# A change to a kernel

A Trainium2 kernel in raw Bass. Each change is traced through the code before it is run; then its result is given, and at the end why.

## The inputs

The reference program's inputs, by name, type and shape:

~~~text
x: float32 [3125, 256]
src: int32 [50000]
dst: int32 [50000]
edge_weight: float32 [50000]
L0_gnn_weight1: float32 [64, 256]
L0_gnn_weight2: float32 [64, 256]
L0_gnn_gamma: float32 [256]
L0_gnn_beta: float32 [256]
L0_ffn_W_gat: float32 [256, 16]
L0_ffn_att_src: float32 [4, 4]
L0_ffn_att_dst: float32 [4, 4]
L0_ffn_b_gat: float32 [16]
L0_ffn_ln_gamma: float32 [16]
L0_ffn_ln_beta: float32 [16]
L0_ffn_W1: float32 [4, 256, 512]
L0_ffn_b1: float32 [4, 512]
L0_ffn_W2: float32 [4, 512, 256]
L0_ffn_b2: float32 [4, 256]
L0_ffn_edge_index: int32 [2, 32768]
L1_gnn_W_qkv: float32 [256, 768]
L1_gnn_b_qkv: float32 [768]
L1_gnn_W_out: float32 [256, 256]
L1_gnn_b_out: float32 [256]
L1_ffn_gate_w: float32 [256, 16]
L1_ffn_gate_b: float32 [16]
L1_ffn_w1: float32 [16, 256, 512]
L1_ffn_b1: float32 [16, 512]
L1_ffn_w2: float32 [16, 512, 256]
L1_ffn_b2: float32 [16, 256]
L1_ffn_gamma: float32 [256]
L1_ffn_beta: float32 [256]
~~~

## The kernel

This version passes the check below. Parts that the changes do not touch are left out, as marked.

~~~python
from contextlib import ExitStack
import concourse.bass as bass
from concourse import mybir
F32 = mybir.dt.float32
BF16 = mybir.dt.bfloat16
I32 = mybir.dt.int32
ALU = mybir.AluOpType
ACT = mybir.ActivationFunctionType
AX = mybir.AxisListType.X
P = 128
N = 3125
D = 256
NT = -(-N // P)
NP = NT * P
TAIL_ROWS = N - (NT - 1) * P
GT = 5
NG = NT // GT
# ... lines 18 to 20 left out
NH = 32
# ... lines 22 to 31 left out
GI = 16
NGI = NI // GI
IU = 112
NU = 4 * IU
# ... lines 36 to 42 left out
DB = 70
# ... lines 44 to 46 left out
class Count:
    def __init__(self, eng, sem):
        self.eng, self.sem, self.base, self.n, self.start = eng, sem, 0, 0, 0
    def inc(self, ins):
        ins.then_inc(self.sem, 1)
        self.n += 1
    def wait(self):
        if not (isinstance(self.base, int) and self.base + self.n == 0):
            self.eng.wait_ge(self.sem, self.base + self.n)
    def seq(self, ins):
        self.inc(ins)
        self.wait()
    def at(self, i, per):
        if isinstance(i, int) and i == 0:
            self.start = self.base + self.n
        self.base, self.n, self.per = self.start + i * per, 0, per
    def end(self, trips):
        assert self.n == self.per, f"passes count {self.n}, said {self.per}"
        self.base, self.n = self.start + trips * self.per, 0
def loop(eng, trips, body):
    body(0)
    if trips > 1:
        with eng.Fori(1, trips) as i:
            body(i)
def zero(i):
    return isinstance(i, int) and i == 0
def row(tile, t):
    return tile[:, bass.ds(t, 1), :].rearrange("p a d -> p (a d)")
def table_rows(tab):
    return tab.rearrange("(t p) f -> p t f", p=P)
def kernel_body(nc, x, src, dst, edge_weight, g0_w1, g0_w2, g0_gamma, g0_beta, f0_wgat,
# ... lines 78 to 85 left out
    def phase():
# ... lines 87 to 94 left out
        def sb(name, shape, dt=F32):
            return ctx.enter_context(nc.sbuf_tensor(name + tag, shape, dt))
        def ps(name, shape, dt=F32):
            return ctx.enter_context(nc.psum_tensor(name + tag, shape, dt))
        def sem(name):
            own_sems.append(nc.alloc_semaphore(name=name + tag))
            return own_sems[-1]
        return ctx, sb, ps, sem
    def keep_sb(ctx, name, shape, dt=F32):
        return ctx.enter_context(nc.sbuf_tensor(name, shape, dt))
    ticks = {}
    def hold(eng, sem, value):
        if isinstance(value, int):
            eng.wait_ge(sem, value)
        else:
            name = str(eng.engine)
            if name not in ticks:
                ticks[name] = top.enter_context(nc.semaphore("tick_" + name.split(".")[-1]))
            eng.wait_ge(sem, value)
            eng.sem_inc(ticks[name], 1)
    with top:
        weights_in = top.enter_context(nc.semaphore("weights_in"))
        X = keep_sb(top, "X", [P, NT, D])
        ident = keep_sb(top, "ident", [P, P])
# ... lines 119 to 123 left out
        eps_col = keep_sb(top, "eps_col", [P, 1])
# ... lines 125 to 137 left out
        def start_phase():
            ctx, sb, ps, sem = phase()
            with ctx:
# ... lines 141 to 143 left out
                with nc.Block() as block:
                    @block.gpsimd
                    def _(pool):
                        nc.gpsimd.iota(ii[:, :], pattern=[[1, P]], base=0, channel_multiplier=0).then_inc(iotas, 1)
                        nc.gpsimd.iota(ip[:, :], pattern=[[0, 1]], base=0, channel_multiplier=1).then_inc(iotas, 1)
                    @block.sync
                    def _(sp):
                        sp.dma_start(X[:, 0:NT - 1, :], table_rows(x[0:(NT - 1) * P, :])).then_inc(x_in, 16)
                        sp.wait_ge(cleared, 1)
                        sp.dma_start(X[0:TAIL_ROWS, NT - 1, :], x[(NT - 1) * P:N, :]).then_inc(x_in, 16)
                        sp.wait_ge(x_in, 32)
                    @block.vector
                    def _(dve):
                        c = Count(dve, made)
                        v.memset(X[:, NT - 1, :], 0.0).then_inc(cleared, 1)
# ... lines 159 to 165 left out
        def items_phase(srcI, dlI, wI, tile_row, key_rows, nbrU, dlN, tile_u, goal_rows):
            ctx, sb, ps, sem = phase()
            with ctx:
# ... lines 169 to 187 left out
                psS, psT = ps("psS", [P, 512]), ps("psT", [P, 512])
# ... lines 189 to 196 left out
                with nc.Block() as block:
                    @block.gpsimd
                    def _(pool):
                        nc.gpsimd.iota(ip4i[:, :], pattern=[[IB, 4]], base=0, channel_multiplier=1).then_inc(iotas, 1)
                        nc.gpsimd.iota(rowi[:, :], pattern=[[1, NI]], base=0, channel_multiplier=0).then_inc(iotas, 1)
                        nc.gpsimd.iota(odd[:, :], pattern=[[0, 1]], base=0, channel_multiplier=1).then_inc(iotas, 1)
                        nc.gpsimd.iota(ip4ui[:, :], pattern=[[IU, 4]], base=0, channel_multiplier=1).then_inc(iotas, 1)
                        nc.gpsimd.iota(rowui[:, :], pattern=[[1, NU]], base=0, channel_multiplier=0).then_inc(iotas, 1)
                    @block.sync
                    def _(sp):
                        sp.wait_ge(padded, 1)
                        for o, dr in ((raw[0], dst), (raw[1], src), (rawf[2], edge_weight)):
                            sp.dma_start(o[:, 0:3, :], dr[0:3 * P * P].rearrange("(k p e) -> p k e", p=P, e=P)).then_inc(e_in, 16)
                            sp.dma_start(o[0:F3, 3, :], dr[3 * P * P:FULL * P].rearrange("(p e) -> p e", e=P)).then_inc(e_in, 16)
                            sp.dma_start(o[F3:F3 + 1, 3, 0:REST], dr[FULL * P:E1].unsqueeze(0)).then_inc(e_in, 16)
# ... lines 212 to 214 left out
                        for n in range(2):
                            at = n * (NU * P + 1)
                            sp.dma_start(goal_rows[at:at + 1].unsqueeze(0), edge[:, n:n + 1]).then_inc(k_out, 16)
# ... lines 218 to 221 left out
                    def _(dve):
# ... lines 223 to 229 left out
                        dve.sem_inc(padded, 1)
# ... lines 231 to 245 left out
                        dve.sem_inc(below_t, 1)
# ... lines 247 to 253 left out
                        for k in range(4):
                            c.inc(v.tensor_scalar(spread[:, k, :], ident[:, 0:IB], tp[:, k:k + 1], None, ALU.mult))
                        c.wait()
                        dve.sem_inc(spread_s, 1)
                        dve.wait_ge(tiles_s, 1)
                        c.inc(v.tensor_copy(tile_row[:, :], psT[:, 0:NI]))
                        c.seq(v.tensor_copy(tile_f[:, :], psT[:, 0:NI]))
                        c.seq(v.tensor_tensor(chunk_f[:, :], rowf[:, :], tile_f[:, :], ALU.subtract))
                        for k in range(4):
                            c.inc(v.tensor_scalar(pick[:, k, :], chunk_f[:, :], pc[:, k:k + 1], None, ALU.is_equal))
                        c.wait()
                        dve.sem_inc(picks, 1)
# ... lines 266 to 270 left out
                        c.wait()
# ... lines 272 to 275 left out
                        for k in range(4):
                            c.inc(v.tensor_scalar(spread2[:, k, :], ident[:, 0:IU], tp2[:, k:k + 1], None, ALU.mult))
                        c.wait()
                        dve.sem_inc(units_s, 1)
# ... lines 280 to 285 left out
                        c.wait()
                        dve.sem_inc(picks_u, 1)
                        dve.wait_ge(keys_s, 1)
                        c.seq(v.tensor_copy(keyS[:, :, :].rearrange("p k e -> p (k e)"), psK[:, :]))
                        dve.sem_inc(keys_s, 1)
                        dve.wait_ge(units, 1)
                        c.seq(v.scalar_tensor_tensor(dlN[:, 0:NU], tile_2[:, :], float(P), psI[0][:, 0:NU], ALU.mult, ALU.subtract))
                        c.inc(v.tensor_scalar(own[:, :], dlN[:, 0:NU], 0.0, None, ALU.is_le))
                        c.inc(v.tensor_scalar(rowu[:, :], rowu[:, :], 1.0, None, ALU.add))
                        c.wait()
# ... lines 296 to 298 left out
                        c.seq(v.tensor_tensor(goal[:, :], goal[:, :], rowu[:, :], ALU.subtract))
                        dve.sem_inc(goals, 1)
# ... lines 301 to 304 left out
                    def _(pe):
# ... lines 306 to 309 left out
                        for k in range(4):
                            ins = nc.tensor.matmul(psT[:, k * IB:(k + 1) * IB], ones[0:IB, :], spread[0:IB, k, :], start=True, stop=True)
# ... lines 312 to 315 left out
                                ins = nc.tensor.matmul(psI[n][:, 0:NI], rawf[n][:, k, :], pick[:, k, :], start=(k == 0), stop=(k == 3))
                        ins.then_inc(items_s, 1)
                        for b in range(4):
                            for k in range(4):
                                ins = nc.tensor.matmul(psK[:, b * P:(b + 1) * P], pick[:, k, b * IB:(b + 1) * IB], rawf[1][:, k, :], start=(k == 0), stop=(k == 3))
                        ins.then_inc(keys_s, 1)
                        pe.wait_ge(units_s, 1)
                        for k in range(4):
                            ins = nc.tensor.matmul(psU[:, k * IU:(k + 1) * IU], ones[0:IU, :], spread2[0:IU, k, :], start=True, stop=True)
                        ins.then_inc(tiles_u, 1)
                        pe.wait_ge(picks_u, 1)
                        for n in range(2):
                            for k in range(4):
                                ins = nc.tensor.matmul(psI[n][:, 0:NU], rawf[n][:, k, :], pick2[:, k, :], start=(k == 0), stop=(k == 3))
                        ins.then_inc(units, 1)
                        pe.wait_ge(goals, 1)
# ... lines 332 to 364 stand in the diff
                        if project:
# ... lines 366 to 472 stand in the diff
                onelo, onehi = sb("onelo", [P, 2, J, P], BF16), sb("onehi", [P, 2, J, NH], BF16)
                zerob = sb("zerob", [P, P], BF16)
                psC = ps("psC", [P, NH])
                built, used, counted, chain = sem("built"), sem("used"), sem("counted"), sem("chain")
                trips = columns // J // 2
                with nc.Block() as block:
                    @block.vector
                    def _(dve):
                        v.memset(zerob[:, :], 0.0).then_inc(chain, 1)
                        dve.wait_ge(chain, 1)
                        def body(i):
                            for s in range(2):
                                cols = bass.ds((i * 2 + s) * J, J)
                                if not zero(i):
                                    hold(dve, used, (i - 1) * 2 + s + 1)
# ... lines 488 to 491 left out
                        loop(dve, trips, body)
# ... lines 493 to 496 left out
                    def _(pe):
                        pe.wait_ge(chain, 1)
                        nc.tensor.matmul(psC[:, :], zerob[:, :], zerob[:, 0:NH], start=True, stop=False)
                        with pe.Fori(0, trips) as i:
# ... lines 501 to 506 left out
        def prefix_block(counts, first, end, endrow, none_row, firstrow=None):
            ctx, sb, ps, sem = phase()
            with ctx:
                psI, psT = ps("psI", [P, 512]), ps("psTot", [P, 512])
                tot, scan, t1 = sb("tot", [P, NH]), sb("scan", [P, NH]), sb("t1", [P, NH])
                summed, chain = sem("summed"), sem("chain")
                with nc.Block() as block:
                    @block.tensor
                    def _(pe):
                        nc.tensor.matmul(psI[:, 0:NH], upper[:, :], counts[:, :], start=True, stop=True)
                        nc.tensor.matmul(psT[:, 0:NH], ones[:, :], counts[:, :], start=True, stop=True).then_inc(summed, 1)
                    @block.vector
                    def _(dve):
                        c = Count(dve, chain)
                        dve.wait_ge(summed, 1)
                        c.seq(v.tensor_copy(tot[:, :], psT[:, 0:NH]))
                        c.seq(v.tensor_tensor_scan(scan[:, :], ones[:, 0:NH], tot[:, :], 0.0, ALU.mult, ALU.add))
                        c.seq(v.tensor_tensor(scan[:, :], scan[:, :], tot[:, :], ALU.subtract))
                        c.seq(v.tensor_tensor(end[:, :], scan[:, :], psI[:, 0:NH], ALU.add))
                        c.seq(v.tensor_tensor(first[:, :], end[:, :], counts[:, :], ALU.subtract))
# ... lines 527 to 529 left out
                        if firstrow is not None:
                            c.seq(v.tensor_scalar(tot[:, :], iota_free[:, 0:NH], float(P), float(none_row), ALU.mult, ALU.add))
                            c.seq(v.tensor_scalar(tot[:, :], tot[:, :], iota_part[:, 0:1], None, ALU.add))
                            c.seq(v.tensor_tensor(scan[:, :], first[:, :], tot[:, :], ALU.subtract))
                            c.seq(v.tensor_tensor(scan[:, :], scan[:, :], t1[:, :], ALU.mult))
                            c.seq(v.tensor_tensor(firstrow[:, :], scan[:, 0:NT], tot[:, 0:NT], ALU.add))
        def run_flags(dve, c, dstf, nextf, NJ, keep, pen, cont, tmp):
            c.seq(v.memset(keep[:, 0:1], 0.0))
            c.seq(v.tensor_tensor(keep[:, 1:NJ], dstf[:, 1:NJ], dstf[:, 0:NJ - 1], ALU.is_equal))
            c.seq(v.tensor_scalar(pen[:, :], keep[:, :], 1.0, BIG, ALU.subtract, ALU.mult))
            c.seq(v.tensor_tensor(tmp[:, 0:1], dstf[:, NJ - 1:NJ], nextf[:, :], ALU.is_equal))
            c.seq(v.scalar_tensor_tensor(cont[:, :], dstf[:, NJ - 1:NJ], 1.0, tmp[:, 0:1], ALU.add, ALU.mult))
            c.seq(v.tensor_scalar(cont[:, :], cont[:, :], 1.0, None, ALU.subtract))
        def sort_phase(E, T, J, key_dram, payloads, keys_dram, table, endrow, none_row, firstrow=None):
            W = 1 + len(payloads)
            outer, osb, _, osem = phase()
            with outer:
                B = -(-T // P)
                TB = T // B
# ... lines 549 to 554 left out
                def load_block():
                    ctx, sb, ps, sem = phase()
                    with ctx:
                        raw = [sb(f"raw{n}", [P, B, P], I32) for n in range(W)]
                        rawf = [sb(f"rawf{n}", [P, B, P]) for n in range(W)]
                        psT = ps("psT", [P, 2, 512])
                        cleared, r_in, floats, turned, copied, k_out = (sem(n) for n in ("cleared", "r_in", "floats", "turned", "copied", "k_out"))
                        n_in, drained = [0], sem("drained")
                        with nc.Block() as block:
                            @block.sync
                            def _(sp):
                                if full < T:
                                    sp.wait_ge(cleared, 1)
                                for n, dr in enumerate([key_dram] + payloads):
                                    for b in range(B):
                                        whole = min(TB, full - b * TB)
                                        o = raw[n] if dr.dtype == I32 else raw[n][:, :, :].bitcast(F32)
                                        sp.dma_start(o[0:whole, b, :], dr[b * TB * P:(b * TB + whole) * P].rearrange("(t e) -> t e", e=P)).then_inc(r_in, 16)
                                        n_in[0] += 16
                                    if rest:
                                        sp.dma_start(o[full % TB:full % TB + 1, full // TB, 0:rest], dr[full * P:E].unsqueeze(0)).then_inc(r_in, 16)
# ... lines 576 to 580 left out
                            def _(dve):
                                c = Count(dve, copied)
                                if full < T:
# ... lines 584 to 586 left out
                                    c.wait()
                                    dve.sem_inc(cleared, 1)
                                dve.wait_ge(r_in, n_in[0])
                                for n, dr in enumerate([key_dram] + payloads):
                                    i0 = raw[n][0:TB, :, :] if dr.dtype == I32 else raw[n][:, :, :].bitcast(F32)[0:TB, :, :]
                                    c.inc(v.tensor_copy(rawf[n][0:TB, :, :], i0))
                                c.wait()
                                dve.sem_inc(floats, 1)
                                m = 0
                                for n, dr in enumerate([key_dram] + payloads):
                                    for b in range(B):
                                        m += 1
                                        dve.wait_ge(turned, m)
                                        o = pay[:, b * TB:(b + 1) * TB, n]
                                        if dr.dtype == I32:
                                            o = o.bitcast(I32)
                                        if n == 0:
                                            c.inc(v.tensor_copy(key[:, b * TB:(b + 1) * TB], psT[:, m % 2, 0:TB]))
                                        c.seq(v.tensor_copy(o, psT[:, m % 2, 0:TB]))
                                        dve.sem_inc(drained, 1)
# ... lines 607 to 614 left out
                            def _(pe):
                                pe.wait_ge(floats, 1)
                                m = 0
                                for n in range(W):
                                    for b in range(B):
# ... lines 620 to 622 left out
                                        nc.tensor.transpose(psT[:, m % 2, 0:TB], rawf[n][0:TB, b, :], ident[0:TB, 0:TB]).then_inc(turned, 1)
                def place_block():
                    ctx, sb, ps, sem = phase()
                    with ctx:
# ... lines 627 to 631 left out
                        grown, base, resets = sb("grown", [P, NH, J + 1]), sb("base", [P, NH, J + 1]), sb("resets", [P, NH, J + 1])
# ... lines 633 to 638 left out
                        psT = ps("psT", [P, 2, 1024], BF16)
                        kb_in = [sem("kb_in0"), sem("kb_in1")]
                        moved = [sem("moved0"), sem("moved1")]
                        built, turned, lows, splits, histed, looked, selected, placed, chain = (
                            sem(n) for n in ("built", "turned", "lows", "splits", "histed", "looked", "selected", "placed", "chain"))
# ... lines 644 to 648 left out
                        with nc.Block() as block:
                            @block.sync
                            def _(sp):
                                def body(i):
                                    for s in range(2):
                                        if not zero(i):
                                            hold(sp, placed, 2 * i + s - 1)
                                        sp.dma_start(kb[:, s, :, :].rearrange("p j e -> p (j e)"),
                                                     keys_dram[bass.ds((2 * i + s) * J * P, J * P)].partition_broadcast(P)).then_inc(kb_in[s], 16)
                                loop(sp, trips, body)
# ... lines 659 to 712 left out
                            def _(pe):
# ... lines 714 to 726 left out
                                def body(i):
                                    for s in range(2):
# ... lines 729 to 735 left out
                                        for u in range(J):
                                            hf, at = u // (J // 2), u % (J // 2)
# ... lines 738 to 770 left out
        def reload_phase(table, NJ, fields, keep, pen, cont):
            ctx, sb, ps, sem = phase()
            with ctx:
# ... lines 774 to 778 left out
                with nc.Block() as block:
                    @block.sync
                    def _(sp):
                        grid = table.rearrange("(p j) w -> p j w", j=NJ)
                        sp.dma_start(rows_in[:, :, :], grid).then_inc(r_in, 16)
                        sp.wait_ge(cleared, 1)
                        sp.dma_start(nexti[0:P - 1, :], grid[1:P, 0, 0:1], allow_slow_non_contiguous=True).then_inc(r_in, 16)
                    @block.vector
                    def _(dve):
# ... lines 788 to 793 left out
                        for n, tile in fields:
                            i0 = rows_in[:, :, n] if tile.dtype == I32 else rows_in[:, :, n].bitcast(F32)
# ... lines 796 to 798 left out
        def gnn0_phase(srcI, dlI, wI, tile_row, key_rows, XN, tile_u, goal_rows):
            ctx, sb, ps, sem = phase()
            with ctx:
# ... lines 802 to 813 left out
                spot = sb("spot", [P, 2, GI], I32)
# ... lines 815 to 822 left out
                with nc.Block() as block:
# ... lines 824 to 843 left out
                    def _(dve):
# ... lines 845 to 855 left out
                        def body(b):
                            c.at(b, 2 * 2)
                            for s in range(2):
# ... lines 859 to 864 left out
                                for u in range(GI):
                                    at = bass.ds(m * GI + u, 1)
# ... lines 867 to 977 left out
        def gnn0_dense():
            ctx, sb, ps, sem = phase()
            with ctx:
# ... lines 981 to 989 left out
                psA, psT = ps("psA", [P, 2, 512]), ps("psT", [P, 2, 512])
# ... lines 991 to 993 left out
                added, turned, columns = sem("added"), sem("turned"), sem("columns")
# ... lines 995 to 998 left out
                with nc.Block() as block:
# ... lines 1000 to 1085 left out
                    def _(act):
# ... lines 1087 to 1102 left out
                        def body(g):
                            if not zero(g):
                                hold(act, mm2, g * GT)
                            for m in range(2):
                                ins = a.activation(tt[:, m, :], O1T[:, m, bass.ds(g * GT * P, GT * P)], ACT.Tanh,
                                                   bias=bia[:, m:m + 1], scale=scl[:, m:m + 1])
                            ins.then_inc(tanhs, 1)
                        loop(act, NG, body)
        def merge_phase(H, F, tails, cont, endrow, table, agg, self_score=None, self_rows=None, eps=None):
# ... lines 1112 to 1130 left out
                    def _(sp):
                        sp.wait_ge(z_ready, 1)
                        sp.dma_start(table[table.shape[0] - 1:table.shape[0], :], zrow[:, :]).then_inc(z_stored, 16)
                    @block.gpsimd
                    def _(pool):
                        pool.wait_ge(z_stored, 16)
                        for t in range(NT):
                            pool.indirect_dma_start(out=own[:, t, :], out_offset=None, in_=table,
                                                    in_offset=bass.IndirectOffsetOnAxis(ap=endrow[:, t:t + 1], axis=0)).then_inc(own_in, 16)
# ... lines 1140 to 1236 left out
                    def _(act):
                        act.wait_ge(targ, 1)
                        a.activation(tw[:, :], tw[:, :], ACT.Exp).then_inc(texp, 1)
                        act.wait_ge(warg, 1)
                        n = 2 + n_self
                        a.activation(wts[:, 0:n, :, :].rearrange("p n t h -> p (n t h)"), wts[:, 0:n, :, :].rearrange("p n t h -> p (n t h)"), ACT.Exp).then_inc(wexp, 1)
# ... lines 1243 to 1248 left out
        def gat_phase(HG, self_score, XNT, b1T, tails):
            H, F, W = 4, 16, 24
            ctx, sb, ps, sem = phase()
            with ctx:
# ... lines 1253 to 1257 left out
                att_in, chain, cleared, blank, stored, moved = (sem(n) for n in ("att_in", "chain", "cleared", "blank", "stored", "moved"))
# ... lines 1259 to 1280 left out
                    def _(pe):
                        pe.wait_ge(b1_in, 16)
                        nc.tensor.transpose(psB[:, 0:E0 * FC0], b1r[:, :], ident[0:E0 * FC0, 0:E0 * FC0]).then_inc(b1_turned, 1)
                    @block.scalar
                    def _(act):
                        act.wait_ge(b1_turned, 1)
                        a.copy(b1T[:, :], psB[:, 0:E0 * FC0]).then_inc(b1_out, 1)
                    @block.gpsimd
                    def _(pool):
                        pool.wait_ge(blank, 16)
                        pool.wait_ge(chain, 4)
                        for t in range(NT):
                            pool.indirect_dma_start(out=adst_tab, out_offset=bass.IndirectOffsetOnAxis(ap=first2[:, t:t + 1], axis=0),
                                                    in_=HG[:, t, F + H:W], in_offset=None).then_inc(moved, 16)
                        pool.wait_ge(moved, 16 * NT)
            ctx, sb, ps, sem = phase()
            with ctx:
# ... lines 1298 to 1309 left out
                w_in, y_stored = [sem("w_in0"), sem("w_in1")], [sem("y_stored0"), sem("y_stored1")]
                hidden, acted, rows_out, rows_read = (sem(n) for n in ("hidden", "acted", "rows_out", "rows_read"))
                staged, spread, args, exps, states, stored, chain = (sem(n) for n in ("staged", "spread", "args", "exps", "states", "stored", "chain"))
                with nc.Block() as block:
# ... lines 1314 to 1398 left out
                    def _(act):
                        def gelu(n):
                            if n >= 2:
                                act.wait_ge(rows_out, (n - 1) * GT)
                            for f in range(FC0):
                                act.wait_ge(hidden, n * FC0 + f + 1)
                                a.activation(hT[:, n % 2, f, :].rearrange("p (a c) -> p a c", a=2), psH[f % 2][:, :, 0:HN], ACT.Gelu,
                                             bias=b1T[:, n // NG * FC0 + f:n // NG * FC0 + f + 1]).then_inc(acted, 1)
                        runs = disp_tab.rearrange("(p j) f -> p j f", j=DB)
                        pieces = [runs[:, b * J1:(b + 1) * J1, :] for b in range(DB // J1)]
# ... lines 1409 to 1451 left out
                got, chain = [sem(f"got{g}") for g in range(NG)], sem("chain")
# ... lines 1453 to 1455 left out
                    def _(sp):
                        load_biases(sp)
                        for g in range(NG):
                            for e in range(E0):
                                sp.dma_start(Y[:, e, g * GT:(g + 1) * GT, :], table_rows(ye_tab[e])[:, g * GT:(g + 1) * GT, :]).then_inc(got[g], 16)
# ... lines 1461 to 1473 left out
        def router_phase(agg, SC):
            F = 16
            ctx, sb, ps, sem = phase()
            with ctx:
                prm = sb("prm", [P, 3, F])
                mu, var, sq = sb("mu", [P, NT]), sb("var", [P, NT]), sb("sq", [P, NT, F])
                prm_in, vars_, rooted, chain = sem("prm_in"), sem("vars"), sem("rooted"), sem("chain")
                with nc.Block() as block:
                    @block.sync
                    def _(sp):
                        for n, dr in enumerate((f0_bgat, f0_lng, f0_lnb)):
                            sp.dma_start(prm[:, n, :], dr.partition_broadcast(P)).then_inc(prm_in, 16)
# ... lines 1486 to 1507 left out
                    def _(act):
                        act.wait_ge(vars_, 1)
                        a.activation(var[:, :], var[:, :], ACT.Sqrt, bias=eps_col[:, :], scale=1.0 / F).then_inc(rooted, 1)
# ... lines 1511 to 1544 left out
                    def _(act):
                        act.wait_ge(arg, 1)
                        a.activation(e2[:, :], e2[:, :], ACT.Exp).then_inc(exped, 1)
        def second_biases(block, sb, ps, sem, E, G, b2, acc, act_last=None):
            b2s, gS, gT = sb("b2s", [E, D]), sb("gS", [P, GT, E]), sb("gT", [E, GT, P])
            psG, psA = ps("psG", [P, 2, 512]), ps("psA", [P, 2, 512])
            b2_in, gs, turned, gts, biased, added = (sem(n) for n in ("b2_in", "gs", "turned", "gts", "biased", "added"))
# ... lines 1552 to 1589 left out
        E3, FF3 = f1_w1.shape[0], f1_w1.shape[2]
        FC3 = FF3 // P
# ... lines 1592 to 1601 left out
                    def _(act):
                        for k in range(2):
                            act.dma_start(W1r[:, k, :, :], f1_w1[:, k * P:(k + 1) * P, :].rearrange("e p f -> p e f")).then_inc(weights_in, 16)
                        for f in range(FC3):
                            act.dma_start(W2r[:, f, :, :], f1_w2[:, f * P:(f + 1) * P, :].rearrange("e p d -> p e d")).then_inc(weights_in, 16)
# ... lines 1607 to 1616 left out
                chain, marked, summed, placed, moved = (sem(n) for n in ("chain", "marked", "summed", "placed", "moved"))
# ... lines 1618 to 1623 left out
                    def _(sp):
                        sp.dma_start(b1r[:, :], f1_b1.rearrange("e (c p) -> (e c) p", p=P)).then_inc(b1_in, 16)
                    @block.scalar
                    def _(act):
                        act.wait_ge(b1_turned, 1)
                        a.copy(b1T[:, :], psB[:, 0:E * FC3]).then_inc(b1_out, 1)
                    @block.tensor
                    def _(pe):
                        pe.wait_ge(marked, 1)
                        nc.tensor.matmul(psI[:, 0:E * NT], upper[:, :], flat(both[:, :, :]), start=True, stop=True)
                        nc.tensor.matmul(psTot[:, 0:E * NT], ones[:, :], flat(both[:, :, :]), start=True, stop=True).then_inc(summed, 1)
                        pe.wait_ge(b1_in, 16)
                        nc.tensor.transpose(psB[:, 0:E * FC3], b1r[:, :], ident[0:E * FC3, 0:E * FC3]).then_inc(b1_turned, 1)
# ... lines 1637 to 1679 left out
                    def _(pool):
                        pool.wait_ge(placed, 1)
                        for t in range(NT):
                            for n in range(2):
                                pool.indirect_dma_start(out=disp_tab, out_offset=bass.IndirectOffsetOnAxis(ap=pos[:, n, t:t + 1], axis=0),
                                                        in_=XNR[:, t, :], in_offset=None).then_inc(moved, 16)
                        pool.wait_ge(moved, 16 * 2 * NT)
# ... lines 1687 to 1697 left out
                    sem(n) for n in ("turned", "columns", "w1_copied", "hidden", "acted", "rows_out", "rows_read"))
# ... lines 1699 to 1705 left out
                    def _(pool):
                        pool.wait_ge(beta_in, 16)
                        nc.gpsimd.tensor_tensor(X[:, :, :], X[:, :, :], bet[:, :].unsqueeze(1).broadcast_to([P, NT, D]), ALU.add).then_inc(shifted, 1)
# ... lines 1709 to 1801 left out
                st, mv, sd, rs = sb("st", [P, NT, 6]), sb("mv", [P, NT, 2]), sb("sd", [P, NT]), sb("rs", [P, NT])
# ... lines 1803 to 1823 left out
                    def _(pool):
                        for t in range(NT):
                            for n in range(2):
                                pool.indirect_dma_start(out=chosen_y[:, n, t, :], out_offset=None, in_=y_tab,
                                                        in_offset=bass.IndirectOffsetOnAxis(ap=pos[:, n, t:t + 1], axis=0)).then_inc(got[t // GT], 16)
# ... lines 1829 to 1861 left out
        def attention_phase(nbrU, dlN, tile_u, Qs, acc):
# ... lines 1863 to 1865 left out
            QU = 4
            HP, RING, LAG = GI // QU, 2 * GI // QU, 5
# ... lines 1868 to 1931 left out
                        def products(b, k):
                            s, u, q = k // HP, k % HP * QU, RING * b + k
                            hold(dve, kv_in[k], 16 * QU * (b + 1))
                            hold(dve, expanded, q + 1)
                            v.tensor_tensor(KV[:, s, u:u + QU, 0:D], KV[:, s, u:u + QU, 0:D], psQ[:, k % 2, :].rearrange("p (x d) -> p x d", d=D),
                                            ALU.mult).then_inc(q_read, 1)
# ... lines 1938 to 2183 left out
                psT, psO = ps("psT", [P, 2, 512]), ps("psO", [P, 2, 512])
                w_in, summed, turned, columns, done, added, chain = (sem(n) for n in ("w_in", "summed", "turned", "columns", "done", "added", "chain"))
                with nc.Block() as block:
                    @block.sync
                    def _(sp):
                        sp.dma_start(wo[:, :, :], g1_wout.rearrange("(k p) n -> p k n", p=P)).then_inc(w_in, 16)
                        sp.dma_start(bo[:, :], g1_bout.partition_broadcast(P)).then_inc(w_in, 16)
                        sp.dma_start(XNR[:, :, :], table_rows(xn_tab)).then_inc(w_in, 16)
# ... lines 2192 to 2229 left out
                    def _(act):
                        def body(g):
                            for s in range(GT):
                                hold(act, turned, g * GT + s + 1)
                                if not zero(g):
                                    hold(act, done, g * GT)
                                a.copy(ut[:, :, s, :], psT[:, s % 2, 0:D].rearrange("p (k c) -> p k c", k=2)).then_inc(columns, 1)
                        loop(act, NG, body)
# ... lines 2238 to 2313 left out
def kernel(**inputs):
# ... lines 2315 to 2320 left out
    for name in _INS:
        arr = _np.ascontiguousarray(inputs[name])
        arrays[f"in_{name}_dram"] = arr
        args.append(nc.dram_tensor(f"in_{name}_dram", arr.shape, _mybir.dt.from_np(arr.dtype), kind="ExternalInput").ap())
# ... lines 2325 to 2328 left out
~~~

## The check

Each version is built for the chip and then run in the instruction-level simulator with its race detector on. The run must end, and the outputs must be finite and agree with the reference within bounds. A version can fail by a data race, a semaphore race, a deadlock, NaN or inf, wrong values, a read of memory that it has not written, or a refusal by the build. The simulator fills memory that was never written with NaN and refuses most reads of bytes that still belong to an earlier tile. The race detector takes semaphore waits and drains, with what follows from them, as order. Queue order serves between TensorE's matmuls and transposes, except in the row-tile case below; on another engine it does not order a compute instruction's write after an earlier compute instruction's read, whatever the distance. It also counts as data races, when nothing orders them, two engines on one PSUM bank and 32-partition quadrant, reads included; two matmuls from different row tiles of one tiling mode into one bank and quadrant; and two Pool instructions in which different Q7 cores both read or both write the same 16 partitions, the cores being counted from each operand's start partition. A wait on an engine's compute instruction covers its earlier compute instructions. Most reads of SBUF or PSUM bytes last written under another tensor's name are refused, padding included.

## Change 1, to the kernel above

~~~diff
--- before.py
+++ after.py
@@ -332,33 +332,36 @@
                         for b in range(4):
                             ins = nc.tensor.transpose(psU[0:IU, b * P:(b + 1) * P], goal[:, b * IU:(b + 1) * IU], ident[:, :])
                         ins.then_inc(goals_t, 1)
-        def norm_phase(table=None, rows_keep=None, cols_keep=None, project=None, q_keep=None):
+        def norm_phase(table=None, rows_keep=None, cols_keep=None, project=None, q_keep=None, fetch=None):
             ctx, sb, ps, sem = phase()
             with ctx:
                 turn = cols_keep is not None or project is not None
-                st, mv = sb("st", [P, GT, 6]), sb("mv", [P, GT, 2])
-                sd, rs = sb("sd", [P, GT]), sb("rs", [P, GT])
-                xn = sb("xn", [P, GT, D])
-                stats, rooted, chain, normed = sem("stats"), sem("rooted"), sem("chain"), sem("normed")
-                stored, copied, xn_free = sem("stored"), sem("copied"), sem("xn_free")
+                st, mv = sb("st", [P, NT, 6]), sb("mv", [P, NT, 2])
+                sd, rs = sb("sd", [P, NT]), sb("rs", [P, NT])
+                xn = rows_keep if rows_keep is not None else sb("xn", [P, 2 * GT, D])
+                stats, rooted, chain, normed = (sem(n) for n in ("stats", "rooted", "chain", "normed"))
+                stored = [sem("stored0"), sem("stored1")]
+                row_at = lambda t: t if rows_keep is not None else t % (2 * GT)
                 if turn:
                     turned, columns = sem("turned"), sem("columns")
                     psT = ps("psT", [P, 2, 512])
-                    xt = sb("xt", [P, 2, GT, P])
+                    xt = cols_keep if cols_keep is not None else sb("xt", [P, 2, 2, GT * P])
+                    group_at = lambda g: g if cols_keep is not None else g % 2
                 to_tables = False
                 if project:
                     w_dram, PN, bias, sink = project
-                    w_in, projected, evacuated, p_stored = sem("w_in"), sem("projected"), sem("evacuated"), sem("p_stored")
+                    w_in, projected, evacuated = sem("w_in"), sem("projected"), sem("evacuated")
+                    p_stored = [sem("p_stored0"), sem("p_stored1")]
                     wp = sb("wp", [P, 2, PN])
                     psP = ps("psP", [P, 2, 512 * -(-PN // 512)])
                     bb = sb("bb", [P, PN])
                     to_tables = isinstance(sink, list)
                     if to_tables:
                         Q0 = D if q_keep is not None else 0
-                        pr, pr_free = sb("pr", [P, GT, PN - Q0]), sem("pr_free")
+                        pr = sb("pr", [P, 2 * GT, PN - Q0])
                     cuts = [(0, PN, 0)] if PN <= 512 else [(0, 256, 0), (256, PN, 512)]
                     n_w = 16 * (1 + (bias is not None))
-                n_keep = (rows_keep is not None) + (cols_keep is not None)
+                tiles = lambda g: range(g * GT, (g + 1) * GT)
                 with nc.Block() as block:
                     @block.sync
                     def _(sp):
@@ -366,107 +369,120 @@
                             sp.dma_start(wp[:, :, :], w_dram.rearrange("(k p) n -> p k n", p=P)).then_inc(w_in, 16)
                             if bias is not None:
                                 sp.dma_start(bb[:, :], bias.partition_broadcast(P)).then_inc(w_in, 16)
-                        with sp.Fori(0, NG) as g:
+                        def store_projected(g):
+                            sp.wait_ge(evacuated, (g + 1) * GT)
+                            for tab, a0, w in sink:
+                                sp.dma_start(table_rows(tab)[:, g * GT:(g + 1) * GT, :], pr[:, g % 2 * GT:(g % 2 + 1) * GT, a0:a0 + w]).then_inc(p_stored[g % 2], 16)
+                        for g in range(NG):
                             if table is not None:
+                                a0 = row_at(g * GT)
                                 sp.wait_ge(normed, (g + 1) * GT)
-                                sp.dma_start(table_rows(table)[:, bass.ds(g * GT, GT), :], xn[:, :, :]).then_inc(stored, 16)
-                            if to_tables:
-                                hold(sp, evacuated, (g + 1) * GT)
-                                for tab, a0, w in sink:
-                                    sp.dma_start(table_rows(tab)[:, bass.ds(g * GT, GT), :], pr[:, :, a0:a0 + w]).then_inc(p_stored, 16)
+                                sp.dma_start(table_rows(table)[:, g * GT:(g + 1) * GT, :], xn[:, a0:a0 + GT, :]).then_inc(stored[g % 2], 16)
+                            if to_tables and g:
+                                store_projected(g - 1)
+                        if to_tables:
+                            store_projected(NG - 1)
+                            for s in range(2):
+                                sp.wait_ge(p_stored[s], 16 * len(sink) * ((NG + 1 - s) // 2))
                         if table is not None:
-                            sp.wait_ge(stored, 16 * NG)
-                        if to_tables:
-                            sp.wait_ge(p_stored, 16 * NG * len(sink))
+                            for s in range(2):
+                                sp.wait_ge(stored[s], 16 * ((NG + 1 - s) // 2))
                     @block.vector
                     def _(dve):
                         c = Count(dve, chain)
-                        def group(g):
-                            c.at(g, 2 * GT + 1)
-                            for s in range(GT):
-                                c.inc(v.bn_stats(st[:, s, :], row(X, g * GT + s)))
-                            hold(dve, chain, c.base + c.n)
-                            for s in range(GT):
-                                c.inc(v.bn_aggr(mv[:, s, :], st[:, s, :]))
-                            hold(dve, chain, c.base + c.n)
-                            dve.sem_inc(stats, 1)
-                            hold(dve, rooted, g + 1)
-                            c.inc(v.reciprocal(rs[:, :], sd[:, :]))
-                            hold(dve, chain, c.base + c.n)
-                            if not zero(g):
-                                hold(dve, xn_free, g)
-                            for s in range(GT):
-                                v.tensor_scalar(xn[:, s, :], row(X, g * GT + s), mv[:, s, 0:1], rs[:, s:s + 1],
-                                                ALU.subtract, ALU.mult).then_inc(normed, 1)
-                            if project:
-                                if to_tables and not zero(g):
-                                    hold(dve, pr_free, g)
-                                for s in range(GT):
-                                    hold(dve, projected, g * GT + s + 1)
-                                    for a0, a1, spot in cuts:
-                                        if to_tables and a0 < Q0:
-                                            o = row(q_keep, g * GT + s)
-                                        else:
-                                            o = pr[:, s, a0 - Q0:a1 - Q0] if to_tables else row(sink, g * GT + s)[:, a0:a1]
-                                        i0 = psP[:, s % 2, spot:spot + a1 - a0]
-                                        ins = v.tensor_tensor(o, i0, bb[:, a0:a1], ALU.add) if bias is not None else v.tensor_copy(o, i0)
-                                    ins.then_inc(evacuated, 1)
+                        def statistics(g):
+                            for t in tiles(g):
+                                c.inc(v.bn_stats(st[:, t, :], X[:, t, :]))
+                            c.wait()
+                            for t in tiles(g):
+                                ins = v.bn_aggr(mv[:, t, :], st[:, t, :])
+                            ins.then_inc(stats, 1)
+                        def evacuate(g):
+                            for t in tiles(g):
+                                dve.wait_ge(projected, t + 1)
+                                if to_tables and g >= 2 and t == g * GT:
+                                    dve.wait_ge(p_stored[g % 2], 16 * len(sink) * (g // 2))
+                                for a0, a1, spot in cuts:
+                                    if to_tables and a0 < Q0:
+                                        o = q_keep[:, t, :]
+                                    else:
+                                        o = pr[:, t % (2 * GT), a0 - Q0:a1 - Q0] if to_tables else sink[:, t, a0:a1]
+                                    i0 = psP[:, t % 2, spot:spot + a1 - a0]
+                                    ins = v.tensor_tensor(o, i0, bb[:, a0:a1], ALU.add) if bias is not None else v.tensor_copy(o, i0)
+                                ins.then_inc(evacuated, 1)
+                        statistics(0)
+                        for g in range(NG):
+                            if g + 1 < NG:
+                                statistics(g + 1)
+                            dve.wait_ge(rooted, g + 1)
+                            c.seq(v.reciprocal(rs[:, g * GT:(g + 1) * GT], sd[:, g * GT:(g + 1) * GT]))
+                            if rows_keep is None and g >= 2:
+                                if turn:
+                                    dve.wait_ge(turned, (g - 1) * GT)
+                                if table is not None:
+                                    dve.wait_ge(stored[g % 2], 16 * (g // 2))
+                            for t in tiles(g):
+                                v.tensor_scalar(xn[:, row_at(t), :], X[:, t, :], mv[:, t, 0:1], rs[:, t:t + 1], ALU.subtract, ALU.mult).then_inc(normed, 1)
+                            if project and g:
+                                if g == 1:
+                                    dve.wait_ge(w_in, n_w)
+                                evacuate(g - 1)
                         if project:
-                            dve.wait_ge(w_in, n_w)
-                        loop(dve, NG, group)
+                            evacuate(NG - 1)
                     @block.scalar
                     def _(act):
-                        with act.Fori(0, NG) as g:
-                            hold(act, stats, g + 1)
-                            a.activation(sd[:, :], mv[:, :, 1], ACT.Sqrt, bias=eps_col[:, :]).then_inc(rooted, 1)
+                        pieces = []
+                        if fetch is not None:
+                            Wu, Wd = fetch
+                            half = E3 // 2
+                            pieces = [(Wu[:, c, h * half:(h + 1) * half, :], f1_w1[h * half:(h + 1) * half, c * P:(c + 1) * P, :].rearrange("e p f -> p e f"))
+                                      for h in range(2) for c in range(2)]
+                            pieces += [(Wd[:, f, :, :], f1_w2[:, f * P:(f + 1) * P, :].rearrange("e p d -> p e d")) for f in range(FC3)]
+                        def root(g):
+                            act.wait_ge(stats, g + 1)
+                            a.activation(sd[:, g * GT:(g + 1) * GT], mv[:, g * GT:(g + 1) * GT, 1], ACT.Sqrt, bias=eps_col[:, :]).then_inc(rooted, 1)
+                        def lay(g):
+                            for t in tiles(g):
+                                act.wait_ge(turned, t + 1)
+                                if cols_keep is None and g >= 2:
+                                    act.wait_ge(projected, t - 2 * GT + 1)
+                                a.copy(xt[:, group_at(g), :, t % GT * P:(t % GT + 1) * P], psT[:, t % 2, 0:D].rearrange("p (k c) -> p k c", k=2)).then_inc(columns, 1)
+                        root(0)
+                        for g in range(NG):
+                            if g + 1 < NG:
+                                root(g + 1)
                             if turn:
-                                for s in range(GT):
-                                    hold(act, turned, g * GT + s + 1)
-                                    a.copy(xt[:, :, s, :], psT[:, s % 2, 0:D].rearrange("p (k c) -> p k c", k=2)).then_inc(columns, 1)
-                            if rows_keep is not None:
-                                hold(act, normed, (g + 1) * GT)
-                                a.copy(rows_keep[:, bass.ds(g * GT, GT), :], xn[:, :, :]).then_inc(copied, 1)
-                            if cols_keep is not None:
-                                hold(act, columns, (g + 1) * GT)
-                                a.copy(cols_keep[:, bass.ds(g, 1), :, :].rearrange("p a k c -> p (a k c)"),
-                                       xt[:, :, :, :].rearrange("p k s c -> p (k s c)")).then_inc(copied, 1)
+                                lay(g)
+                            for tile, dr in pieces[2 * g:2 * g + 2]:
+                                act.dma_start(tile, dr).then_inc(weights_in, 16)
                     @block.tensor
                     def _(pe):
-                        if project:
-                            pe.wait_ge(w_in, n_w)
-                        def group(g):
-                                for s in range(GT):
-                                    hold(pe, normed, g * GT + s + 1)
-                                    if not zero(g) or s >= 2:
-                                        hold(pe, columns, g * GT + max(s - 1, 0))
-                                    nc.tensor.transpose(psT[:, s % 2, 0:P], xn[:, s, 0:P], ident[:, :])
-                                    nc.tensor.transpose(psT[:, s % 2, P:D], xn[:, s, P:D], ident[:, :]).then_inc(turned, 1)
+                        def turn_rows(g):
+                            for t in tiles(g):
+                                pe.wait_ge(normed, t + 1)
+                                if t >= 2:
+                                    pe.wait_ge(columns, t - 1)
+                                nc.tensor.transpose(psT[:, t % 2, 0:P], xn[:, row_at(t), 0:P], ident[:, :])
+                                nc.tensor.transpose(psT[:, t % 2, P:D], xn[:, row_at(t), P:D], ident[:, :]).then_inc(turned, 1)
+                        def products(g):
+                            for t in tiles(g):
+                                pe.wait_ge(columns, t + 1)
+                                if t >= 2:
+                                    pe.wait_ge(evacuated, t - 1)
+                                for a0, a1, spot in cuts:
+                                    for k in range(2):
+                                        ins = nc.tensor.matmul(psP[:, t % 2, spot:spot + a1 - a0], xt[:, group_at(g), k, t % GT * P:(t % GT + 1) * P],
+                                                               wp[:, k, a0:a1], start=(k == 0), stop=(k == 1))
+                                ins.then_inc(projected, 1)
+                        if turn:
+                            turn_rows(0)
+                            if project:
+                                pe.wait_ge(w_in, n_w)
+                            for g in range(NG):
+                                if g + 1 < NG:
+                                    turn_rows(g + 1)
                                 if project:
-                                    for s in range(GT):
-                                        hold(pe, columns, g * GT + s + 1)
-                                        if not zero(g) or s >= 2:
-                                            hold(pe, evacuated, g * GT + max(s - 1, 0))
-                                        for a0, a1, spot in cuts:
-                                            for k in range(2):
-                                                ins = nc.tensor.matmul(psP[:, s % 2, spot:spot + a1 - a0], xt[:, k, s, :],
-                                                                       wp[:, k, a0:a1], start=(k == 0), stop=(k == 1))
-                                        ins.then_inc(projected, 1)
-                        if turn:
-                            loop(pe, NG, group)
-                    @block.gpsimd
-                    def _(pool):
-                        with pool.Fori(0, NG) as g:
-                            hold(pool, normed, (g + 1) * GT)
-                            if turn:
-                                hold(pool, columns, (g + 1) * GT)
-                            if table is not None:
-                                hold(pool, stored, 16 * (g + 1))
-                            if n_keep:
-                                hold(pool, copied, n_keep * (g + 1))
-                            pool.sem_inc(xn_free, 1)
-                            if to_tables:
-                                hold(pool, p_stored, 16 * len(sink) * (g + 1))
-                                pool.sem_inc(pr_free, 1)
+                                    products(g)
         def count_block(lo, hi, columns, J, counts):
             ctx, sb, ps, sem = phase()
             with ctx:
~~~

### Trace

1. The diff, in order.
   - Signature: adds `fetch=None`.
   - Buffers: `st`, `mv`, `sd`, `rs` grow from 5 to 25 tiles. `xn` becomes `rows_keep` or a 10-row ring. `xt` becomes `cols_keep` or a two-group ring. `pr` becomes a 10-row ring. PSUM shapes are kept.
   - Semaphores: `stored` and `p_stored` become pairs; `copied`, `xn_free`, `pr_free` go.
   - Sync: unrolled stores, with projected stores one group behind.
   - Vector: `statistics` one group ahead, `evacuate` one group behind.
   - Scalar: `root` one group ahead, `lay` straight into `xt`; optional DMAs.
   - Tensor: `turn_rows` one group ahead of `products`.
   - Pool block removed.

2. Constants. N = 3125 gives NT = 25, GT = 5, NG = 5. Tiles run 0 to 24; ring rows for groups 0..4 start at 0, 5, 0, 5, 0.

3. Statistics chain. Does each same-engine read wait for its write? `statistics(0)` increments `chain` to 5 and waits 5; `bn_aggr` follows, and its last instruction raises `stats` to 1. That wait covers the four earlier ones. `statistics(1)` waits 10; the reciprocal takes 11 and waits. `Count` no longer calls `at`, so base stays 0 and n is the running total, matching every increment on `chain`. `tensor_scalar` reads `mv` with no direct wait on `bn_aggr`, but `dve.wait_ge(rooted, g + 1)` follows from the Scalar engine's wait on `stats`. Each group has its own slice of `mv`, `sd` and `rs`, so `statistics(g + 1)` touches nothing that `root(g)` reads. The chain is closed.

4. `xn` ring. Can group 2 overwrite rows that are still read? At g = 2, `turned >= 5` covers tiles 0..4 and `stored[0] >= 16` covers the group 0 store. At g = 3, `turned >= 10` and `stored[1] >= 16`. At g = 4, `turned >= 15` and `stored[0] >= 32`. These are exactly the readers that the removed Pool block collected for `xn_free`. With `rows_keep`, every tile has its own row and nothing is reused. The old copies that raised `copied` no longer exist, so they leave no reader.

5. Store semaphores. Can another DMA's increments meet a wait early? Group 2's store is issued after `normed >= 15`, hence after the Vector engine saw `stored[0] >= 16`; group 4's likewise follows the 32. With `rows_keep`, several stores share one semaphore, but the only wait is the final total. `(NG + 1 - s) // 2` is 3 for s = 0 and 2 for s = 1: groups 0, 2, 4 and 1, 3. The Trainium skill's DMA page warns that an early wait can be filled by another DMA's partial increments; here each wait equals the total of everything issued by then.

6. `pr` ring. `evacuate(2)` waits `p_stored[0]` at 16·len(sink) before tile 10; group 2's store needs `evacuated >= 15`, so only group 0 counts. `evacuate(3)` uses `p_stored[1]`, and `evacuate(4)` needs 32·len(sink), groups 0 and 2. The wait sits at the first tile and so covers all five. `store_projected(g)` waits `evacuated >= 5(g+1)` before reading. No early write remains.

7. `xt` ring and PSUM. For tile 10, `lay` waits `projected >= 1`, the product of tile 0 at the same slot and columns; for tile 24, `projected >= 15`, which is tile 14. With `cols_keep`, groups are separate. Transpose t writes bank t%2 after `columns >= t - 1`, so tile t-2 has been copied: t = 2 waits 1, t = 24 waits 23. The Scalar engine then works on the other bank. Products into `psP` wait `evacuated >= t - 1` likewise, and the counted instruction is the last of the cuts. `products` waits `columns >= t + 1`, and `evacuate` waits `projected >= t + 1`. No bank conflict follows.

8. Weights. The Tensor engine waits `w_in` after `turn_rows(0)`, before any product. The Vector engine waits it at g = 1, just before `evacuate(0)`, the first read of `bb`. Both DMAs are in `n_w`. `wp` and `bb` are ordered.

9. Is there a cycle among the look-aheads? Vector: S0, S1, normalise 0, S2, normalise 1, evacuate 0, S3, normalise 2, evacuate 1. Scalar: R0, R1, L0, R2, L1, R3, L2. Tensor: T0, T1, P0, T2, P1. T1 at tile 7 needs `columns` 6, from L1; L1 follows R2, which needs S2, and S2 precedes evacuate 0. So T1 completes, P0 runs against evacuate 0, then S3 releases R3 and L2. L2 needs `projected` 1, from P0. T2 needs normalise 2, which precedes evacuate 1. The middle repeats: T3 needs L3, after R4, after S4, which stands before normalise 3 and follows evacuate 1, fed by P1. At the end P4 meets `evacuate(NG - 1)` with L4 done.

10. Does Sync close a cycle? Its order is store 0, store 1, projected 0, store 2, projected 1, and so on. Normalise 3 needs store 1, issued ahead of projected 0. Evacuate 2 needs projected 0, which needs evacuate 0 only. Evacuate 4 needs projected 2, issued after store 3, which needs normalise 3. Evacuate 3 needs projected 1, which needs store 2 and evacuate 1. Every requirement points backward.

11. Operands. The old copy into `cols_keep` named its dims a, k, c with k·c = 1280 and flattened (k s c); `xt[:, group_at(g), :, ...]` with k = 2 and c = 640 puts the same values at the same offsets. The exact allocations of `rows_keep` and `cols_keep`, and the callers, are left out. `XNR` is loaded by a sync DMA from `xn_tab`; the Trainium skill says casting DMAs need GpSimd, which points to one dtype for both. A cast that the old copies may have hidden is not shown by any printed line.

12. `fetch` and ends. No printed caller passes `fetch`, so `pieces` is empty and `weights_in` is untouched. The last `evacuated` value with a kept sink had no waiter before the change either, so its order across the block rests on the block's end as before. With `project`, the final `columns` count, formerly awaited by Pool too, is still awaited by the Tensor engine in `products`.

13. Space. Without keeps, `xn` and `xt` each grow from 5 to 10 KiB, and `pr` doubles (20 KiB if 512 wide). Other tensors are left out, so no total can be formed; removing the separate `xn` and `xt` under keeps gives some back.

14. Weighing. No printed line yields a fault. The riskiest new access is the write into `xn` rows 0..4 at g = 2, closed by `dve.wait_ge(turned, (g - 1) * GT)` and `dve.wait_ge(stored[g % 2], 16 * (g // 2))`. What stays open is the dtype or shape of the kept tiles and the space. The forecast is a pass.

Verdict before the run: it passes the check (chance of passing: 80 in 100).

### Result

The version passed the check. It also gave the right result on a Trainium2 chip.

## Why change 1 passed

A near version failed with a semaphore race:

~~~text
SemaphoreRace: DVE (I-8546) waits for semaphore $105 stored_19 >= 16, which can be met by SP (I-8442) (incremented it to 16) and also by SP (I-8444) (incremented it to 32): on hardware the wait may pass after either.
~~~

From that version to this one:

~~~diff
--- before.py
+++ after.py
@@ -340,5 +340,6 @@
                 sd, rs = sb("sd", [P, NT]), sb("rs", [P, NT])
                 xn = rows_keep if rows_keep is not None else sb("xn", [P, 2 * GT, D])
-                stats, rooted, chain, normed, stored = (sem(n) for n in ("stats", "rooted", "chain", "normed", "stored"))
+                stats, rooted, chain, normed = (sem(n) for n in ("stats", "rooted", "chain", "normed"))
+                stored = [sem("stored0"), sem("stored1")]
                 row_at = lambda t: t if rows_keep is not None else t % (2 * GT)
                 if turn:
@@ -350,5 +351,6 @@
                 if project:
                     w_dram, PN, bias, sink = project
-                    w_in, projected, evacuated, p_stored = sem("w_in"), sem("projected"), sem("evacuated"), sem("p_stored")
+                    w_in, projected, evacuated = sem("w_in"), sem("projected"), sem("evacuated")
+                    p_stored = [sem("p_stored0"), sem("p_stored1")]
                     wp = sb("wp", [P, 2, PN])
                     psP = ps("psP", [P, 2, 512 * -(-PN // 512)])
@@ -371,17 +373,19 @@
                             sp.wait_ge(evacuated, (g + 1) * GT)
                             for tab, a0, w in sink:
-                                sp.dma_start(table_rows(tab)[:, g * GT:(g + 1) * GT, :], pr[:, g % 2 * GT:(g % 2 + 1) * GT, a0:a0 + w]).then_inc(p_stored, 16)
+                                sp.dma_start(table_rows(tab)[:, g * GT:(g + 1) * GT, :], pr[:, g % 2 * GT:(g % 2 + 1) * GT, a0:a0 + w]).then_inc(p_stored[g % 2], 16)
                         for g in range(NG):
                             if table is not None:
                                 a0 = row_at(g * GT)
                                 sp.wait_ge(normed, (g + 1) * GT)
-                                sp.dma_start(table_rows(table)[:, g * GT:(g + 1) * GT, :], xn[:, a0:a0 + GT, :]).then_inc(stored, 16)
+                                sp.dma_start(table_rows(table)[:, g * GT:(g + 1) * GT, :], xn[:, a0:a0 + GT, :]).then_inc(stored[g % 2], 16)
                             if to_tables and g:
                                 store_projected(g - 1)
                         if to_tables:
                             store_projected(NG - 1)
-                            sp.wait_ge(p_stored, 16 * NG * len(sink))
+                            for s in range(2):
+                                sp.wait_ge(p_stored[s], 16 * len(sink) * ((NG + 1 - s) // 2))
                         if table is not None:
-                            sp.wait_ge(stored, 16 * NG)
+                            for s in range(2):
+                                sp.wait_ge(stored[s], 16 * ((NG + 1 - s) // 2))
                     @block.vector
                     def _(dve):
@@ -398,5 +402,5 @@
                                 dve.wait_ge(projected, t + 1)
                                 if to_tables and g >= 2 and t == g * GT:
-                                    dve.wait_ge(p_stored, 16 * len(sink) * (g - 1))
+                                    dve.wait_ge(p_stored[g % 2], 16 * len(sink) * (g // 2))
                                 for a0, a1, spot in cuts:
                                     if to_tables and a0 < Q0:
@@ -417,5 +421,5 @@
                                     dve.wait_ge(turned, (g - 1) * GT)
                                 if table is not None:
-                                    dve.wait_ge(stored, 16 * (g - 1))
+                                    dve.wait_ge(stored[g % 2], 16 * (g // 2))
                             for t in tiles(g):
                                 v.tensor_scalar(xn[:, row_at(t), :], X[:, t, :], mv[:, t, 0:1], rs[:, t:t + 1], ALU.subtract, ALU.mult).then_inc(normed, 1)
~~~

The riskiest place is the reuse of `xn` rows 0..4 at g = 2, while the stores of groups 0 and 1 may both be in flight.

In the near version both stores raise one `stored`, and the Vector engine waits `16 * (g - 1)` = 16. Group 1's store needs only `normed >= 10`, which is met before g = 2. The message says `stored_19 >= 16` can be met by I-8442 and by I-8444. These are likely the stores of groups 0 and 1; the message does not name the groups. The Trainium skill's DMA page supplies the rule: a DMA's 16 increments come from engines that finish independently, so a second DMA in flight can fill the count before the first has landed, and it asks for one semaphore per in-flight slot.

Here `.then_inc(stored[g % 2], 16)` parts them. At g = 2 the wait is `stored[0]` at `16 * (g // 2)` = 16. The next increment of `stored[0]` is group 2's, issued after `normed >= 15`, hence after that wait. At g = 3 `stored[1]` needs 16, and at g = 4 `stored[0]` needs 32, the sum of groups 0 and 2.

`p_stored` was paired likewise: `evacuate(2)` waits for group 0's full total, and group 2's stores need `evacuated >= 15`. The message names only `stored`; a run with only `p_stored` left single is not run.

The trace in hindsight. The forecast was right. Step 5 decided it: it asked whether another DMA's increments can meet a wait early, and closed it because group 2's store follows the Vector engine's own wait on `stored[0]`. Step 6 did the same for `pr`, and step 4 gave the waits 16, 16 and 32.

One word is too strong: step 10 says that projected 0 "needs evacuate 0 only", but store 1 stands ahead of it in Sync's queue and waits `normed >= 10`. Normalise 1 precedes evacuate 0, so this too points backward and step 10's conclusion holds. Recounted: `chain` at 5, 10 and 11; `projected` at 1 for tile 10 and 15 for tile 24; final store counts of 3 and 2.

Step 11 guessed the dtype and shape of the kept tiles, step 12 rested on the unprinted end of the block and on callers, and step 13 could form no total. The pass settles these doubts for this build and its callers.

To carry over. When a software pipeline lets two DMA stores be in flight, check that every increment which an intermediate wait on a store semaphore does not count is ordered after that wait or after the increments that it counts. A ring of two slots meets this with a semaphore per slot, provided a slot's next store is ordered after the wait on its previous one or after that one's increments.
